# A change to a kernel

A Trainium2 kernel in raw Bass. Each change is traced through the code before it is run; then its result is given, and at the end why.

## The inputs

From the reference program:

~~~python
kernel_name = 'mk_decoder_postln_d1_seqx_r8_706f54'
~~~

The reference program's inputs, by name, type and shape:

~~~text
x: float32 [4, 512, 128]
ctx_1024: float32 [4, 77, 128]
L0_attn_W_in: float32 [642, 128]
L0_attn_conv_w: float32 [384, 1, 4]
L0_attn_conv_b: float32 [384]
L0_attn_A_log: float32 [2]
L0_attn_dt_bias: float32 [2]
L0_attn_D_skip: float32 [2]
L0_attn_W_out: float32 [128, 256]
L0_xattn_Wq: float32 [128, 128]
L0_xattn_bq: float32 [128]
L0_xattn_Wk: float32 [128, 128]
L0_xattn_bk: float32 [128]
L0_xattn_Wv: float32 [128, 128]
L0_xattn_bv: float32 [128]
L0_xattn_Wo: float32 [128, 128]
L0_xattn_bo: float32 [128]
L0_ffn_router_w: float32 [8, 128]
L0_ffn_w1: float32 [8, 256, 128]
L0_ffn_v1: float32 [8, 256, 128]
L0_ffn_w2: float32 [8, 256, 128]
~~~

## The kernel

This version passes the check below. Parts that the changes do not touch are left out, as marked.

~~~python
from contextlib import ExitStack
import numpy as np
import concourse.bass as bass
from concourse import mybir
F32 = mybir.dt.float32
F32R = mybir.dt.float32r
U32 = mybir.dt.uint32
ALU = mybir.AluOpType
ACT = mybir.ActivationFunctionType
AX = mybir.AxisListType
P = 128
NB, L, D = 4, 512, 128
NT = L // P
NS = 64
NC = 3
TAPS = 4
NH = 2
HA, DH, G, J = 16, 8, 4, 4
S = 77
E, FC = 8, 2
U = E * FC
EPS = 1e-5
UNDERFLOW = -110.0
LOG_TERMS = 8
SCALE = float(DH) ** -0.5
CW, CB, ALOG, DTB, DSK, BQ, BK = 0, 12, 15, 17, 19, 21, 25
NSMALL = 29
IDENT, TRI, LAST, ONES, MQ, MK, KEEP, IND, SELC, IOTA = 0, 128, 256, 384, 512, 513, 514, 515, 531, 539
NCST = 547
WZ, WX, WDT = 0, 256, 640
# ... lines 31 to 48 left out
def decoder_kernel(nc, x_feat, x_tok, ctx_feat, small, cst, bo_row, w_in, w_out, wq, wk, wv, wo,
                   router, w1, v1, w2, bv_row, out):
    with ExitStack() as ctx:
        def sb(name, shape, dt=F32):
            return ctx.enter_context(nc.sbuf_tensor(name, shape, dt))
        def sem(name):
            return ctx.enter_context(nc.semaphore(name))
# ... lines 56 to 73 left out
        ident = con[:, IDENT:IDENT + P]
# ... lines 75 to 93 left out
        xs = sb("xs", [P, NC, L])
# ... lines 95 to 98 left out
        res = [sb(f"res{k}", [P, NT, D]) for k in range(3)]
# ... lines 100 to 135 left out
        x1bo = res[0]
        def xtok(h, c):
            return raw[:, h, TAPS - 1 + c * P:TAPS - 1 + (c + 1) * P]
        F = [ctx.enter_context(nc.psum_tensor(f"front{i}", [P, 512], F32)) for i in range(4)]
        M = [ctx.enter_context(nc.psum_tensor(f"moe{i}", [P, 512], F32)) for i in range(3)]
        Y = ctx.enter_context(nc.psum_tensor("moe_y", [P, 512], F32))
        XB = (M[0], M[1], M[2])
        ZB = (M[0], M[1])
        CB = (M[2], F[1])
        KB = (M[0], M[1], M[2], Y)
        ld_x0, ld_x, ld_tok, ld_late, ld_ctx, ld_w, ld_c, ld_moe = (sem(n) for n in (
            "ld_x0", "ld_x", "ld_tok", "ld_late", "ld_ctx", "ld_w", "ld_c", "ld_moe"))
        c_low, stored = sem("c_low"), sem("stored")
# ... lines 149 to 165 left out
        def reach(eng, name, b, k, alone=False):
            if k <= 0:
                return
            v = counts[name] * b + k
            if not isinstance(v, int):
                if alone:
                    v = eng.to_reg(v)
                    eng.wait_ge(ld_c, 32)
                eng.wait_ge(done[name], v)
            elif v > 0:
                eng.wait_ge(done[name], v)
        def row(b):
            return bass.ds(b * L, L)
        block = ctx.enter_context(nc.Block())
        LAST_TAP = (2, 0, 1)
        AT_CONV, AT_SCAN, AT_GATE, AT_NORM, AT_QUERY, AT_MAX, AT_SCORE = (
            range(0, 3), range(3, 5), range(5, 7), range(7, 9), range(9, 10), range(10, 12), range(12, 16))
        def at_score(g):
            return AT_SCORE[2 * g:2 * g + 2]
        @block.sync
        def _(sp):
            sp.dma_start(win, w_in).then_inc(ld_w, 16)
            sp.dma_start(xf[:, 0:L], x_feat[:, 0:L]).then_inc(ld_x0, 16)
            sp.dma_start(con[:, :], cst).then_inc(ld_c, 16)
            sp.dma_start(sm[:, :], small).then_inc(ld_c, 16)
            sp.dma_start(xf[:, L:], x_feat[:, L:]).then_inc(ld_x, 16)
            sp.dma_start(cx, ctx_feat).then_inc(ld_ctx, 16)
            sp.dma_start(wqk[:, 1, :], wk).then_inc(ld_ctx, 16)
            sp.dma_start(wqk[:, 0, :], wq).then_inc(ld_ctx, 16)
            sp.dma_start(wvs[:, :], wv).then_inc(ld_ctx, 16)
            sp.dma_start(wout[:, :, :], w_out).then_inc(ld_late, 16)
            sp.dma_start(bo[:, :], bo_row).then_inc(ld_late, 16)
            sp.dma_start(bv[:, :], bv_row).then_inc(ld_late, 16)
            sp.dma_start(wos[:, :], wo).then_inc(ld_late, 16)
            sp.dma_start(wr[:, :], router).then_inc(ld_late, 16)
            sp.dma_start(w1s[:, 0, :], w1).then_inc(ld_moe, 16)
            sp.dma_start(w1s[:, 1, :], v1).then_inc(ld_moe, 16)
            sp.dma_start(w2s[:, :, :], w2).then_inc(ld_moe, 16)
            def load_tokens(b):
                reach(sp, "res0", b - 1, 1)
                sp.dma_start(xt[:, :, :], x_tok[:, b, :, :]).then_inc(ld_tok, 16)
            def lower_c(b):
                reach(sp, "csd_r", b - 1, 2)
                reach(sp, "gdot", b - 1, 1)
                reach(sp, "xs_r", b, 1)
                reach(sp, "pv", b - 1, 3)
                sp.dma_start(clow[:, :], xs[NS:P, 2, :]).then_inc(c_low, 16)
            def store(b):
                reach(sp, "norm2", b, 4)
                sp.dma_start(out[:, b, :, :], res[2][:, :, :]).then_inc(stored, 16)
            load_tokens(0)
            lower_c(0)
            with sp.Fori(1, NB) as b:
                load_tokens(b)
                lower_c(b)
                store(b - 1)
                total = sp.to_reg(16 * b)
                sp.wait_ge(ld_c, 32)
                sp.wait_ge(stored, total)
            store(NB - 1)
            sp.wait_ge(stored, 16 * NB)
        @block.tensor
        def _(pe):
            def split3(o, wH, wL, xH, xL, signal):
                pe.matmul(o, wH, xH, start=True, stop=False)
                pe.matmul(o, wH, xL, start=False, stop=False)
                pe.matmul(o, wL, xH, start=False, stop=True).then_inc(signal, 1)
# ... lines 233 to 238 left out
            def sums():
# ... lines 240 to 243 left out
                pe.matmul(F[2][:, 0:NB * NT * NH].rearrange("p (b c) -> p b c", b=NB), last,
                          sc[:, :, 0, :], start=True, stop=True).then_inc(su["end_p"], 1)
            def keys():
                pe.wait_ge(su["high"], 6)
                pe.wait_ge(su["low"], 6)
                pe.wait_ge(su["end_d"], 1)
                pe.wait_ge(su["total"], 1)
                for g in range(G):
                    split3(KB[g][:, 0:NB * S], wkH[:, g * P:(g + 1) * P], wkL[:, g * P:(g + 1) * P],
                           cxH, cxL, su["key_p"])
            def values_in():
# ... lines 255 to 258 left out
                mm.then_inc(su["val_p"], 1)
            def unit(m, u):
                e, f = divmod(u, FC)
                for which in range(2):
                    k = 2 * u + which
                    if k >= 3:
                        reach(pe, "moe_u" if (k - 3) % 2 == 0 else "moe_h", m, (k - 3) // 2 + 1)
                    w = slice(u * P, (u + 1) * P)
                    if k == 0:
                        reach(pe, "x2h", m, 1)
                    pe.matmul(M[k % 3][:, :], w1H[:, which, w], x2H[:, :], start=True, stop=False)
                    pe.matmul(M[k % 3][:, :], w1L[:, which, w], x2H[:, :], start=False, stop=False)
                    if k == 0:
                        reach(pe, "x2l", m, 1)
                    pe.matmul(M[k % 3][:, :], w1H[:, which, w], x2L[:, :], start=False, stop=True).then_inc(done["ab"], 1)
                if u >= 2:
                    down(m, u - 2)
            def down(m, u):
                if u == 0:
                    reach(pe, "lgv", m, 2)
                elif u % FC == 0:
                    reach(pe, "ye_r", m, u // FC)
                reach(pe, "moe_h", m, u + 1)
                for t in range(NT):
                    mm = pe.matmul(Y[:, t * D:(t + 1) * D], mt_h[:, u % 3, t * P:(t + 1) * P], w2s[:, u, :],
                                   start=(u % FC == 0 and t == 0), stop=(u % FC == FC - 1 and t == NT - 1))
                mm.then_inc(done["w2d"], 1)
            def logits(b):
                reach(pe, "x2c_r", b, 1)
                for t in range(NT):
                    mm = pe.matmul(Y[:, t * E:(t + 1) * E], x2c[:, t * P:(t + 1) * P], wr[:, :],
                                   start=True, stop=True)
                mm.then_inc(done["logit"], 1)
            def experts_end(m):
                down(m, U - 2)
                down(m, U - 1)
            def units(m, which):
                if m is not None:
                    for u in which:
                        unit(m, u)
            def columns(m):
                reach(pe, "norm1", m, 4)
                for t in range(NT):
                    mm = pe.transpose(F[0][:, t * P:(t + 1) * P], res[1][:, t, :], ident)
                mm.then_inc(done["x2T"], 1)
            def attention_out(b):
                reach(pe, "att_r", b, 1)
                for t in range(NT):
                    mm = pe.matmul(F[0][:, t * D:(t + 1) * D], att[:, t * P:(t + 1) * P], wos[:, :],
                                   start=True, stop=True)
                mm.then_inc(done["wo_d"], 1)
            def project(bank, b, col):
                split3(bank[:, :], winH[:, col:col + P], winL[:, col:col + P],
                       xfH[:, row(b)], xfL[:, row(b)], done["proj"])
            def project_x(b):
                for i in range(NC):
                    project(XB[i], b, WX + i * P)
            def project_z(b):
                for h in range(NH):
                    reach(pe, "tap0", b, h + 1)
                    project(ZB[h], b, WZ + h * P)
            def sums_as_rows(b, h):
                if h == 0:
                    reach(pe, "scb_r", b, 1)
                    reach(pe, "tap0", b, NC)
                for c in range(NT):
                    col = scb[:, 0, NH * c + h:NH * c + h + 1]
                    mm = pe.matmul(CB[h][:, c * P:(c + 1) * P], col.to_broadcast([P, P]), ident,
                                   start=True, stop=True)
                mm.then_inc(done["csb"], 1)
            def x_by_tokens(b, h):
                reach(pe, "xs_r", b, h + 2)
                if h == 1:
                    reach(pe, "x2l", b - 1, 1)
                for c in range(NT):
                    mm = pe.transpose(F[(3, 0)[h]][:, c * P:(c + 1) * P], xs[:, h, c * P:(c + 1) * P], ident)
                mm.then_inc(done["xtT"], 1)
            def scores(b, h):
                i = h % 2
                reach(pe, "prob", b, h - 1)
                pe.matmul(F[i][0:S, :], kst[:, h, :], qst[:, h // J, :], start=True, stop=False)
                pe.matmul(F[i][0:S, :], sel[:, h:h + 1].to_broadcast([P, S]), mt[:, :],
                          start=False, stop=True).then_inc(done["ksc"], 1)
            def values(b, g):
                reach(pe, "prob", b, J * g + J)
                if g == 0:
                    reach(pe, "copies", b, 8)
                for j in range(J):
                    mm = pe.matmul(F[3][32 * j:32 * j + 32, :], ones[:, 32 * g:32 * g + 32], pr[:, g % 2, j, :],
                                   start=(g == 0), stop=(g == G - 1))
                if g == G - 1:
                    mm.then_inc(done["psum"], 1)
                for j in range(J):
                    mm = pe.matmul(F[2][32 * j:32 * j + 32, :], vst[:, J * g + j, :], pr[:, g % 2, j, :],
                                   start=(g == 0), stop=(g == G - 1))
                mm.then_inc(done["pv"], 1)
            def second_half(m, b):
                if b is not None:
                    project_x(b)
                for h in range(HA // 2, HA):
                    scores(m, h)
                    g, j = divmod(h, J)
                    if j == J - 1:
                        values(m, g - 1)
                    if h == HA - 3 and b is not None:
                        project_z(b)
                        sums_as_rows(b, 0)
                values(m, G - 1)
            def front(b, m):
                if m is not None:
                    second_half(m, b)
                else:
                    project_x(b)
                    steps()
                    pe.wait_ge(su["zero"], 5)
                    pe.wait_ge(su["sel"], 1)
                    pe.wait_ge(su["dt_x"], 1)
                    project_z(b)
                    sums()
                    for h in range(NH):
                        sums_as_rows(b, h)
                if m is not None:
                    sums_as_rows(b, 1)
                    attention_out(m)
                else:
                    reach(pe, "gz_r", b, NH)
                x_by_tokens(b, 0)
                reach(pe, "dd_r", b, 8, alone=True)
                for c in range(NT - 1):
                    mm = pe.transpose(F[1][:, c * NS:(c + 1) * NS], xs[0:NS, 2, c * P:(c + 1) * P], ident[0:NS, 0:NS])
                mm.then_inc(done["btT"], 1)
                pe.wait_ge(c_low, 16 * (b + 1))
                for c in range(NT):
                    mm = pe.matmul(F[2][:, c * P:(c + 1) * P], xs[0:NS, 2, c * P:(c + 1) * P],
                                   clow[:, c * P:(c + 1) * P], start=True, stop=True)
                mm.then_inc(done["gdot"], 1)
                if m is not None:
                    columns(m)
                    reach(pe, "gz_r", b, NH)
                    unit(m, 0)
                    logits(m)
                x_by_tokens(b, 1)
                units(m, AT_CONV[1:])
                if m is None:
                    keys()
                units(m, AT_SCAN)
                reach(pe, "bw_r", b, 6)
                reach(pe, "xtok_r", b, 2)
                for h in range(NH):
                    for c in range(NT - 1):
                        mm = pe.matmul(F[(1, 3)[h]][0:NS, c * P:(c + 1) * P], bw[:, h, c, :],
                                       xtok(h, c), start=True, stop=True)
                    mm.then_inc(done["upd"], 1)
                for h in range(NH):
                    reach(pe, "m_r", b, h + 1)
                    reach(pe, "csd_r", b, h + 1)
                    for c in range(NT):
                        o = F[(0, 2)[h]][:, c * P:(c + 1) * P]
                        mm = pe.matmul(o, xtok(h, c), dd[:, h, c * P:(c + 1) * P],
                                       start=True, stop=(c == 0))
                        if c:
# ... lines 420 to 436 left out
                for t in range(NT):
                    mm = pe.transpose(F[3][:, t * P:(t + 1) * P], x1[:, t, :], ident)
                mm.then_inc(done["x1T"], 1)
                reach(pe, "x1h", b, 1)
                reach(pe, "x1l", b, 1)
                for g in range(G):
                    split3(F[g][:, :], wqH[:, g * P:(g + 1) * P], wqL[:, g * P:(g + 1) * P],
                           x1H[:, :], x1L[:, :], done["qdot"])
                units(m, AT_QUERY)
                reach(pe, "copies", b, 4)
                for i in range(NT * G):
                    t, g = divmod(i, G)
                    if i in (8, 12):
                        units(m, AT_MAX[i // 4 - 2:i // 4 - 1])
# ... lines 451 to 454 left out
                    pe.matmul(F[g][:, 0:J * S], qst[:, g, t * P:(t + 1) * P],
                              kst[:, J * g:J * g + J, :].rearrange("p j s -> p (j s)"),
                              start=True, stop=True).then_inc(done["tsc"], 1)
                reach(pe, "msplit", b, 3)
                for t in range(NT):
                    mm = pe.transpose(F[0][0:2 * HA, t * P:(t + 1) * P],
                                      smHL[:, t, :, :].rearrange("p k h -> p (k h)"), ident)
                mm.then_inc(done["mT"], 1)
                reach(pe, "mt_r", b, 1)
                for h in range(HA // 2):
                    scores(b, h)
                    g, j = divmod(h, J)
                    if j == 1:
                        units(m, at_score(g))
                values(b, 0)
                if m is not None:
                    experts_end(m)
            pe.wait_ge(ld_w, 16)
            pe.wait_ge(su["high"], 3)
            pe.wait_ge(su["low"], 3)
# ... lines 475 to 493 left out
        def _(act):
            def setup():
                act.wait_ge(ld_w, 16)
                act.activation(winH[:, WZ:WX], win[:, WZ:WX], ACT.Copy, scale=0.5).then_inc(su["high"], 1)
                act.activation(winH[:, WX:WDT], win[:, WX:WDT], ACT.Copy).then_inc(su["high"], 1)
                act.wait_ge(ld_x0, 16)
                act.activation(xfH[:, 0:L], xf[:, 0:L], ACT.Copy).then_inc(su["high"], 1)
                act.wait_ge(su["taps"], 1)
# ... lines 502 to 513 left out
            def sums():
# ... lines 515 to 519 left out
                act.wait_ge(su["low"], 6)
            def keys():
                for g in range(G):
                    act.wait_ge(su["key_p"], g + 1)
                    if g:
                        act.wait_ge(su["keyS"], g)
                    act.activation(k32, KB[g][:, 0:NB * S], ACT.Identity,
                                   bias=sm[:, BK + g:BK + g + 1]).then_inc(su["key32"], 1)
            def setup_experts():
                act.wait_ge(ld_moe, 48)
                act.activation(w1H[:, 0, :], w1s[:, 0, :], ACT.Copy, scale=0.5).then_inc(su["moeH"], 1)
                act.activation(w1H[:, 1, :], w1s[:, 1, :], ACT.Copy).then_inc(su["moeH"], 1)
                act.activation(w1s[:, 0, :], w1s[:, 0, :], ACT.Copy, scale=0.5).then_inc(su["moeH"], 1)
            def expert_out(m, e):
# ... lines 534 to 539 left out
                i.then_inc(done["ye_r"], 1)
            def unit(m, u):
                reach(act, "ab", m, 2 * u + 1)
                reach(act, "moe_h", m, u - 1)
                act.activation(mt_u[:, u % 2, :], M[2 * u % 3][:, :], ACT.Tanh).then_inc(done["tanh_m"], 1)
                if u >= 3 and u % 2 == 1:
                    expert_out(m, u // 2 - 1)
            def units(m, which):
                if m is not None:
                    for u in which:
                        unit(m, u)
            def experts_end(m):
                expert_out(m, E - 1)
            def columns(m):
                reach(act, "x2T", m, 1)
                act.activation(x2H[:, :], F[0][:, :], ACT.Copy).then_inc(done["x2h"], 1)
                act.copy(x2c[:, :], F[0][:, :]).then_inc(done["x2c_r"], 1)
            def router(m):
                reach(act, "lgv", m, 2)
                act.activation(lg[:, 1, :, :], lg[:, 0, :, :], ACT.Exp).then_inc(done["lexp"], 1)
# ... lines 560 to 567 left out
            def tap_before(b, i):
                reach(act, "raw_c", b, i + 1)
                act.activation(tap[:, i, :], raw[:, i, TAPS - 1:], ACT.Copy,
                               scale=cwh[:, TAPS * i + 2:TAPS * i + 3]).then_inc(done["tap_r"], 1)
            def probability(b, h):
                g, j = divmod(h, J)
                reach(act, "ksc", b, h + 1)
                if g >= 2 and j == 0:
                    reach(act, "pv", b, g - 1)
                act.activation(pr[0:S, g % 2, j, :], F[h % 2][0:S, :], ACT.Exp, scale=SCALE).then_inc(done["prob"], 1)
            def second_half(m, b):
                for h in range(HA // 2, HA):
                    k = h - HA // 2
                    if b is not None and k % 2 == 0 and k < 2 * NC:
                        taps_in(b, k // 2)
                    probability(m, h)
                    if b is not None and k % 2 == 0 and k:
                        tap_before(b, k // 2 - 1)
            def front(b, m):
                def decays(h):
                    reach(act, "scb_r", b, 1)
                    reach(act, "csb", b, h + 1)
                    reach(act, "csd_r", b - 1, 2)
                    reach(act, "pv", b - 1, 3)
                    act.activation(ecs[:, h, :], CB[h][0:NS, :], ACT.Exp).then_inc(done["ecs_r"], 1)
                    for c in range(NT):
                        act.activation(dd[:, h, c * P:(c + 1) * P], CB[h][:, c * P:(c + 1) * P], ACT.Relu,
                                       bias=scb[:, 0, NH * c + h:NH * c + h + 1], scale=-1.0).then_inc(done["dd_r"], 1)
                    reach(act, "dd_r", b, NT * (h + 1))
                    act.activation(dd[:, h, :], dd[:, h, :], ACT.Exp, scale=-1.0).then_inc(done["dec"], 1)
                def gate():
                    for h in range(NH):
                        reach(act, "proj", b, 4 + h)
                        reach(act, "gz_r", b - 1, 2)
                        act.activation(gz[:, h, :], ZB[h][:, :], ACT.Tanh).then_inc(done["tanh_z"], 1)
                def silu_x(k):
                    i = LAST_TAP[k]
                    reach(act, "conv", b, 4 + k)
                    act.activation(xs[:, i, :], acc[:, i, :], ACT.Tanh).then_inc(done["tanh_c"], 1)
                if m is not None:
                    second_half(m, b)
# ... lines 609 to 620 left out
                if m is not None:
                    silu_x(0)
                    decays(0)
                    decays(1)
                    silu_x(1)
                    gate()
                    silu_x(2)
                    columns(m)
                    units(m, AT_CONV[0:1])
                    router(m)
                units(m, AT_CONV[1:])
                for h in range(NH):
                    reach(act, "xtT", b, h + 1)
                    for c in range(NT):
                        i = act.mul(xtok(h, c), F[(3, 0)[h]][:, c * P:(c + 1) * P],
                                    scb[:, 1, NH * c + h:NH * c + h + 1])
                    i.then_inc(done["xtok_r"], 1)
                reach(act, "btT", b, 1)
                for h in range(NH):
                    for c in range(NT - 1):
                        act.mul(bw[:, h, c, :], F[1][:, c * NS:(c + 1) * NS],
                                scb[:, 2, NH * c + h:NH * c + h + 1]).then_inc(done["bw_r"], 1)
                units(m, AT_SCAN)
                if m is None:
                    keys()
                    setup_experts()
                units(m, AT_GATE)
                units(m, AT_NORM)
                reach(act, "x1T", b, 1)
                act.activation(x1H[:, :], F[3][:, :], ACT.Copy).then_inc(done["x1h"], 1)
                for g in range(G):
                    reach(act, "qdot", b, g + 1)
                    reach(act, "qst_r", b, g - 1)
                    act.activation(q32[:, g % 2, :], F[g][:, :], ACT.Identity,
                                   bias=sm[:, BQ + g:BQ + g + 1]).then_inc(done["q32_r"], 1)
                    act.activation(qst[:, g, :], F[g][:, :], ACT.Identity,
                                   bias=sm[:, BQ + g:BQ + g + 1]).then_inc(done["qh_r"], 1)
                units(m, AT_QUERY)
                units(m, AT_MAX)
                reach(act, "mT", b, 1)
                act.activation(mt[0:2 * HA, :], F[0][0:2 * HA, :], ACT.Copy).then_inc(done["mt_r"], 1)
                for h in range(HA // 2):
                    g, j = divmod(h, J)
                    probability(b, h)
                    if j == 1:
                        units(m, at_score(g))
                if m is not None:
                    experts_end(m)
            setup()
            front(0, None)
# ... lines 671 to 679 left out
        def _(dve):
            def f32(ap):
                return ap.bitcast(F32)
            def over(ap, n):
                return ap.unsqueeze(1).broadcast_to([ap.shape[0], n, ap.shape[1]])
# ... lines 685 to 687 left out
                def then(i):
                    i.then_inc(su["log1p"], 1)
                    steps[0] += 1
                    dve.wait_ge(su["log1p"], steps[0])
# ... lines 692 to 701 left out
            def setup():
                dve.wait_ge(su["high"], 2)
                dve.scalar_tensor_tensor(winL[:, WZ:WX], win[:, WZ:WX], 0.5, f32(winH[:, WZ:WX]),
                                         ALU.mult, ALU.subtract).then_inc(su["low"], 1)
                dve.tensor_tensor(winL[:, WX:WDT], win[:, WX:WDT], f32(winH[:, WX:WDT]), ALU.subtract).then_inc(su["low"], 1)
                dve.wait_ge(su["high"], 3)
                dve.tensor_tensor(xfL[:, 0:L], xf[:, 0:L], f32(xfH[:, 0:L]), ALU.subtract).then_inc(su["low"], 1)
                dve.wait_ge(ld_c, 32)
                dve.tensor_scalar(cwh[:, :], sm[:, CW:CW + NC * TAPS + NC], 0.5, None, ALU.mult).then_inc(su["taps"], 1)
                dve.wait_ge(su["zero"], 1)
# ... lines 712 to 739 left out
            def sums():
# ... lines 741 to 744 left out
                dve.tensor_tensor(sc[:, :, 2, :], F[2][:, 0:NB * NT * NH].rearrange("p (b c) -> p b c", b=NB),
                                  sc[:, :, 0, :], ALU.subtract).then_inc(su["end_d"], 1)
            def keys():
                for g in range(G):
                    dve.wait_ge(su["key32"], g + 1)
                    if g:
                        dve.wait_ge(su["key_in"], g)
                    dve.tensor_copy(kH, k32).then_inc(su["keyH"], 1)
                    dve.wait_ge(su["keyH"], g + 1)
                    dve.scalar_tensor_tensor(kst0, f32(kH), con[:, MK:MK + 1], k32,
                                             ALU.mult, ALU.add).then_inc(su["keyS"], 1)
                    dve.wait_ge(su["keyS"], g + 1)
                    dve.tensor_scalar(kc[:, :, g, :], kst0.rearrange("p (b s) -> p b s", b=NB),
                                      con[:, KEEP:KEEP + 1], None, ALU.mult).then_inc(su["key_in"], 1)
            def values_in():
                dve.wait_ge(su["val_p"], 1)
                dve.wait_ge(ld_late, 80)
                dve.tensor_tensor(vc[:, :, :], M[0][0:S, :].rearrange("p (b d) -> p b d", b=NB), over(bv[:, :], NB),
                                  ALU.add).then_inc(su["val_in"], 1)
            def unit(m, u):
                a, k = M[2 * u % 3], M[(2 * u + 1) % 3]
                reach(dve, "tanh_m", m, u + 1)
                dve.scalar_tensor_tensor(mt_u[:, u % 2, :], mt_u[:, u % 2, :], 1.0, a[:, :],
                                         ALU.add, ALU.mult).then_inc(done["moe_u"], 1)
                reach(dve, "moe_u", m, u + 1)
                reach(dve, "ab", m, 2 * u + 2)
                reach(dve, "w2d", m, u - 2)
                dve.tensor_tensor(mt_h[:, u % 3, :], mt_u[:, u % 2, :], k[:, :], ALU.mult).then_inc(done["moe_h"], 1)
            def units(m, which):
                if m is not None:
                    for u in which:
                        unit(m, u)
            def statistics(k, b):
                if k == 2:
                    reach(dve, "yadd", b, E)
                else:
                    reach(dve, f"res{k}", b, 1)
                for t in range(NT):
                    dve.bn_stats(bst[:, k, t, :], res[k][:, t, :]).then_inc(done[f"stat{k}"], 1)
                for t in range(NT):
                    reach(dve, f"stat{k}", b, t + 1, alone=True)
                    dve.bn_aggr(mv[:, k, t, :], bst[:, k, t, :]).then_inc(done[f"mv{k}"], 1)
            def normalise(k, b, out):
                reach(dve, f"mv{k}", b, NT)
                reach(dve, f"rstd{k}", b, 1)
                for t in range(NT):
                    dve.tensor_scalar(out[:, t, :], res[k][:, t, :], mv[:, k, t, 0:1], rstd[:, k, 1, t:t + 1],
                                      ALU.subtract, ALU.mult).then_inc(done[f"norm{k}"], 1)
            def front(b, m):
                def tap_one(i, k):
                    dve.scalar_tensor_tensor(acc[:, i, :], raw[:, i, k:k + L], cwh[:, TAPS * i + k:TAPS * i + k + 1],
                                             acc[:, i, :], ALU.mult, ALU.add).then_inc(done["conv"], 1)
                def gate():
                    for h in range(NH):
                        reach(dve, "tanh_z", b, h + 1)
                        dve.scalar_tensor_tensor(gz[:, h, :], gz[:, h, :], 1.0, ZB[h][:, :],
                                                 ALU.add, ALU.mult).then_inc(done["gz_r"], 1)
                def silu_x(k):
                    i = LAST_TAP[k]
                    reach(dve, "tanh_c", b, k + 1)
                    dve.scalar_tensor_tensor(xs[:, i, :], xs[:, i, :], 1.0, acc[:, i, :],
                                             ALU.add, ALU.mult).then_inc(done["xs_r"], 1)
# ... lines 807 to 822 left out
                else:
                    dve.wait_ge(c_low, 16 * b)
                    silu_x(0)
                    add_attention(m)
                    silu_x(1)
                    gate()
                    normalise(1, m, res[1])
                    silu_x(2)
                    low_columns(m)
                    router_logits(m)
                    unit(m, 0)
                units(m, AT_CONV[1:2])
                if m is not None:
                    router(m)
                units(m, AT_CONV[2:])
                reach(dve, "gdot", b, 1)
                for h in range(NH):
                    reach(dve, "mask_r", b, h + 1)
                    dve.tensor_tensor(dd[:, h, :], dd[:, h, :], F[2][:, :], ALU.mult).then_inc(done["m_r"], 1)
                units(m, AT_SCAN)
                for c in range(NT - 1):
                    for h in range(NH):
                        new = F[(1, 3)[h]][0:NS, c * P:(c + 1) * P]
# ... lines 846 to 851 left out
                                                         scb[0:NS, 3, NH * c + h:NH * c + h + 1], new,
                                                         ALU.mult, ALU.add)
                        i.then_inc(done["s_r"], 1)
                for h in range(NH):
                    reach(dve, "ydot", b, h + 1)
                    dve.scalar_tensor_tensor(y1[:, h, :], xs[:, h, :], sm[:, DSK + h:DSK + h + 1],
                                             F[(0, 2)[h]][:, :], ALU.mult, ALU.add).then_inc(done["y1_r"], 1)
                    reach(dve, "y1_r", b, h + 1)
# ... lines 860 to 869 left out
                if m is None:
                    values_in()
                normalise(0, b, x1)
                units(m, AT_NORM[1:])
                reach(dve, "x1h", b, 1)
                dve.tensor_tensor(x1L[:, :], F[3][:, :], f32(x1H[:, :]), ALU.subtract).then_inc(done["x1l"], 1)
                for g in range(G):
                    reach(dve, "qh_r", b, g + 1)
                    dve.scalar_tensor_tensor(qst[:, g, :], f32(qst[:, g, :]), con[:, MQ:MQ + 1], q32[:, g % 2, :],
                                             ALU.mult, ALU.add).then_inc(done["qst_r"], 1)
                units(m, AT_QUERY)
                for i in range(NT * G):
                    t, g = divmod(i, G)
                    if i == 12:
                        units(m, AT_MAX[0:1])
                    reach(dve, "tsc", b, i + 1)
                    dve.tensor_reduce(smax[:, t, J * g:J * g + J], F[g][:, 0:J * S].rearrange("p (j s) -> p j s", j=J),
                                      AX.X, ALU.max).then_inc(done["tmax"], 1)
                reach(dve, "tmax", b, NT * G)
                dve.tensor_copy(smH[:, :, :], smax[:, :, :]).then_inc(done["msplit"], 1)
                reach(dve, "msplit", b, 1)
                dve.tensor_copy(smHL[:, :, 0, :], f32(smH[:, :, :])).then_inc(done["msplit"], 1)
                dve.tensor_tensor(smHL[:, :, 1, :], smax[:, :, :], f32(smH[:, :, :]), ALU.subtract).then_inc(done["msplit"], 1)
                units(m, AT_MAX[1:])
                units(m, AT_SCORE)
                if m is None:
                    dve.wait_ge(su["moeH"], 3)
# ... lines 897 to 906 left out
            def add_attention(b):
                reach(dve, "wo_d", b, 1)
                reach(dve, "bo_r", b, 1)
                dve.tensor_tensor(res[1][:, :, :], F[0][:, :].rearrange("p (t d) -> p t d", t=NT),
                                  x1bo[:, :, :], ALU.add).then_inc(done["res1"], 1)
                statistics(1, b)
            def low_columns(b):
                reach(dve, "x2h", b, 1)
                reach(dve, "x2c_r", b, 1)
                dve.tensor_tensor(x2L[:, :], F[0][:, :], f32(x2H[:, :]), ALU.subtract).then_inc(done["x2l"], 1)
            def per_expert(ap):
                return ap.unsqueeze(2).broadcast_to([P, NT, E])
            def router_logits(b):
                logits = Y[:, 0:NT * E].rearrange("p (t e) -> p t e", t=NT)
                reach(dve, "logit", b, 1)
                dve.tensor_reduce(lmx[:, 0, :], logits, AX.X, ALU.max).then_inc(done["lgv"], 1)
                reach(dve, "lgv", b, 1)
                dve.tensor_tensor(lg[:, 0, :, :], logits, per_expert(lmx[:, 0, :]), ALU.subtract).then_inc(done["lgv"], 1)
            def router(b):
                step = [2]
                def then(i, alone=False):
                    i.then_inc(done["lgv"], 1)
                    step[0] += 1
                    reach(dve, "lgv", b, step[0], alone)
                reach(dve, "lexp", b, 1)
                then(dve.tensor_reduce(lmx[:, 1, :], lg[:, 1, :, :], AX.X, ALU.add))
                then(dve.reciprocal(lmx[:, 2, :], lmx[:, 1, :]))
                then(dve.tensor_tensor(lg[:, 2, :, :], lg[:, 1, :, :], per_expert(lmx[:, 2, :]), ALU.mult), alone=True)
                for t in range(NT):
                    dve.max(top[:, t, :], lg[:, 2, t, :]).then_inc(done["topv"], 1)
                for t in range(NT):
                    reach(dve, "topv", b, t + 1, alone=True)
                    dve.max_index(topi[:, t, :], top[:, t, :], lg[:, 2, t, :]).then_inc(done["topv"], 1)
                reach(dve, "topv", b, 2 * NT)
                then(dve.tensor_copy(topf[:, :, :], topi[:, :, :]))
                then(dve.tensor_tensor(lmx[:, 1, :], top[:, :, 0], top[:, :, 1], ALU.add))
                then(dve.reciprocal(lmx[:, 3, :], lmx[:, 1, :]))
                iota = con[:, IOTA:IOTA + E]
                iotas = over(iota, NT)
                then(dve.tensor_tensor(lg[:, 3, :, :], iotas, per_expert(topf[:, :, 0]), ALU.is_equal))
                then(dve.tensor_tensor(lg[:, 4, :, :], iotas, per_expert(topf[:, :, 1]), ALU.is_equal))
                then(dve.tensor_tensor(lg[:, 3, :, :], lg[:, 3, :, :], lg[:, 4, :, :], ALU.add))
                then(dve.tensor_tensor(lg[:, 4, :, :], lg[:, 2, :, :], lg[:, 3, :, :], ALU.mult))
                then(dve.tensor_tensor(lg[:, 5, :, :], lg[:, 4, :, :], per_expert(lmx[:, 3, :]), ALU.mult))
# ... lines 951 to 965 left out
        def _(pool):
            def setup():
                pool.memset(half[:, :], -0.5).then_inc(su["half"], 1)
                pool.memset(raw[:, :, 0:TAPS - 1], 0.0).then_inc(su["zero"], 1)
                pool.memset(kst[:, :, :].bitcast(F32), 0.0).then_inc(su["zero"], 1)
                pool.memset(vst[:, :, :], 0.0).then_inc(su["zero"], 1)
                pool.memset(mt[:, :].bitcast(F32), 0.0).then_inc(su["zero"], 1)
                pool.wait_ge(su["zero"], 4)
                pool.memset(pr[64:P, :, :, :], 0.0).then_inc(su["zero"], 1)
                pool.wait_ge(su["zero"], 5)
                pool.wait_ge(ld_c, 32)
                pool.tensor_copy(sel[:, :], con[:, IND:IND + HA + E]).then_inc(su["sel"], 1)
            def setup_experts():
                pool.wait_ge(su["moeH"], 2)
                pool.tensor_tensor(w1L[:, 1, :], w1s[:, 1, :], w1H[:, 1, :].bitcast(F32), ALU.subtract).then_inc(su["moeLv"], 1)
            def tap_adds(b):
                for i in range(NC):
                    reach(pool, "tap_r", b, i + 1)
                    pool.tensor_tensor(acc[:, i, 1:], acc[:, i, 1:], tap[:, i, 0:L - 1], ALU.add).then_inc(done["tap_add"], 1)
            def static_copies(b):
                if isinstance(b, int):
                    pool.wait_ge(su["key_in"], G)
                    pool.wait_ge(su["val_in"], 1)
                    pool.wait_ge(su["zero"], 3)
                    pool.wait_ge(done["rstd0"], 1)
                else:
                    reach(pool, "pv", b - 1, G)
                    reach(pool, "scb_r", b, 1)
                for j in range(J):
                    reach(pool, "copies", b, j)
                    rows = slice(32 * j, 32 * j + 32)
                    pool.tensor_copy(kst[rows, j:HA:J, :], kc[rows, b, :, :]).then_inc(done["copies"], 1)
                reach(pool, "copies", b, J)
                for g in range(G):
                    pool.tensor_copy(vst[0:S, J * g:J * g + J, DH * g:DH * g + DH],
                                     vc[:, b, 32 * g:32 * g + 32].rearrange("p (j d) -> p j d", j=J)).then_inc(done["copies"], 1)
            def expert_add(m, e):
# ... lines 1003 to 1008 left out
                pool.tensor_tensor(res[2][:, :, :], ye[:, e % 2, :].rearrange("p (t d) -> p t d", t=NT),
                                   res[1 if e == 0 else 2][:, :, :], ALU.add).then_inc(done["yadd"], 1)
            def unit(m, u):
                if u >= 4 and u % 2 == 0:
                    expert_add(m, u // 2 - 2)
            def experts_end(m):
                expert_add(m, E - 2)
                expert_add(m, E - 1)
                deviation(2, m)
            def units(m, which):
                if m is not None:
                    for u in which:
                        unit(m, u)
# ... lines 1022 to 1026 left out
            def front(b, m):
                if m is None:
                    tap_adds(b)
                    pool.wait_ge(su["end_exp"], 1)
                    pool.wait_ge(su["total"], 1)
                    pool.wait_ge(ld_late, 80)
                pool.tensor_copy(scb[:, :, :], sc[:, b, :, :]).then_inc(done["scb_r"], 1)
                if m is not None:
                    tap_adds(b)
                for h in range(NH):
                    reach(pool, "dec", b, h + 1)
                    dd_h = dd[:, h, :].rearrange("p (c q) -> p c q", c=NT)
                    pool.tensor_tensor(dd_h, dd_h, tri.unsqueeze(1).broadcast_to([P, NT, P]), ALU.mult).then_inc(done["mask_r"], 1)
                    if h == 0 and m is not None:
                        deviation(1, m)
                pool.wait_ge(c_low, 16 * (b + 1))
                for h in range(NH):
                    reach(pool, "ecs_r", b, h + 1)
                    pool.tensor_tensor(ecs[:, h, :], clow[:, :], ecs[:, h, :], ALU.mult).then_inc(done["csd_r"], 1)
                units(m, AT_CONV)
                if m is not None:
                    static_copies(b)
                units(m, AT_SCAN)
                units(m, AT_GATE)
                deviation(0, b)
                if m is None:
                    static_copies(b)
                units(m, AT_NORM)
                reach(pool, "norm0", b, NT)
                pool.tensor_tensor(x1bo[:, :, :], x1[:, :, :], bo[:, :].unsqueeze(1).broadcast_to([P, NT, D]),
                                   ALU.add).then_inc(done["bo_r"], 1)
                if m is None:
                    setup_experts()
                units(m, AT_QUERY)
                units(m, AT_MAX)
                units(m, AT_SCORE)
                if m is not None:
                    experts_end(m)
            setup()
            front(0, None)
# ... lines 1067 to 1072 left out
def kernel(**inputs):
# ... lines 1074 to 1110 left out
    args = {k: nc.dram_tensor(k, v.shape, mybir.dt.from_np(v.dtype), kind="ExternalInput").ap()
            for k, v in arrays.items()}
    out = nc.dram_tensor("out", (P, NB, NT, D), F32, kind="ExternalOutput").ap()
# ... lines 1114 to 1117 left out
~~~

## The check

Each version is built for the chip and then run in the instruction-level simulator with its race detector on. The run must end, and the outputs must be finite and agree with the reference within bounds. A version can fail by a data race, a semaphore race, a deadlock, NaN or inf, wrong values, a read of memory that it has not written, or a refusal by the build. The simulator fills memory that was never written with NaN and refuses most reads of bytes that still belong to an earlier tile.

## Change 1, to the kernel above

~~~diff
--- before.py
+++ after.py
@@ -142,6 +142,7 @@
         XB = (M[0], M[1], M[2])
         ZB = (M[0], M[1])
         CB = (M[2], F[1])
+        TB = (F[3], M[2])
         KB = (M[0], M[1], M[2], Y)
         ld_x0, ld_x, ld_tok, ld_late, ld_ctx, ld_w, ld_c, ld_moe = (sem(n) for n in (
             "ld_x0", "ld_x", "ld_tok", "ld_late", "ld_ctx", "ld_w", "ld_c", "ld_moe"))
@@ -178,10 +179,11 @@
             return bass.ds(b * L, L)
         block = ctx.enter_context(nc.Block())
         LAST_TAP = (2, 0, 1)
-        AT_CONV, AT_SCAN, AT_GATE, AT_NORM, AT_QUERY, AT_MAX, AT_SCORE = (
-            range(0, 3), range(3, 5), range(5, 7), range(7, 9), range(9, 10), range(10, 12), range(12, 16))
-        def at_score(g):
-            return AT_SCORE[2 * g:2 * g + 2]
+        AT_COLUMNS, AT_SCAN, AT_GATE, AT_NORM, AT_QUERY, AT_MAX, AT_SPLIT, AT_ROWS, AT_SCORE = (
+            range(0, 3), range(3, 5), range(5, 7), range(7, 8), range(8, 9), range(9, 11), range(11, 12),
+            range(12, 13), range(13, 16))
+        def at_score(h):
+            return {1: AT_SCORE[0:1], 3: AT_SCORE[1:2], 5: AT_SCORE[2:3]}.get(h, ())
         @block.sync
         def _(sp):
             sp.dma_start(win, w_in).then_inc(ld_w, 16)
@@ -329,9 +331,9 @@
             def x_by_tokens(b, h):
                 reach(pe, "xs_r", b, h + 2)
                 if h == 1:
-                    reach(pe, "x2l", b - 1, 1)
+                    reach(pe, "dd_r", b, 4)
                 for c in range(NT):
-                    mm = pe.transpose(F[(3, 0)[h]][:, c * P:(c + 1) * P], xs[:, h, c * P:(c + 1) * P], ident)
+                    mm = pe.transpose(TB[h][:, c * P:(c + 1) * P], xs[:, h, c * P:(c + 1) * P], ident)
                 mm.then_inc(done["xtT"], 1)
             def scores(b, h):
                 i = h % 2
@@ -355,15 +357,18 @@
             def second_half(m, b):
                 if b is not None:
                     project_x(b)
+                values(m, 0)
                 for h in range(HA // 2, HA):
                     scores(m, h)
                     g, j = divmod(h, J)
                     if j == J - 1:
                         values(m, g - 1)
                     if h == HA - 3 and b is not None:
-                        project_z(b)
                         sums_as_rows(b, 0)
                 values(m, G - 1)
+                if b is not None:
+                    sums_as_rows(b, 1)
+                    project_z(b)
             def front(b, m):
                 if m is not None:
                     second_half(m, b)
@@ -378,11 +383,9 @@
                     for h in range(NH):
                         sums_as_rows(b, h)
                 if m is not None:
-                    sums_as_rows(b, 1)
                     attention_out(m)
-                else:
-                    reach(pe, "gz_r", b, NH)
-                x_by_tokens(b, 0)
+                for h in range(NH):
+                    x_by_tokens(b, h)
                 reach(pe, "dd_r", b, 8, alone=True)
                 for c in range(NT - 1):
                     mm = pe.transpose(F[1][:, c * NS:(c + 1) * NS], xs[0:NS, 2, c * P:(c + 1) * P], ident[0:NS, 0:NS])
@@ -394,14 +397,6 @@
                 mm.then_inc(done["gdot"], 1)
                 if m is not None:
                     columns(m)
-                    reach(pe, "gz_r", b, NH)
-                    unit(m, 0)
-                    logits(m)
-                x_by_tokens(b, 1)
-                units(m, AT_CONV[1:])
-                if m is None:
-                    keys()
-                units(m, AT_SCAN)
                 reach(pe, "bw_r", b, 6)
                 reach(pe, "xtok_r", b, 2)
                 for h in range(NH):
@@ -409,6 +404,14 @@
                         mm = pe.matmul(F[(1, 3)[h]][0:NS, c * P:(c + 1) * P], bw[:, h, c, :],
                                        xtok(h, c), start=True, stop=True)
                     mm.then_inc(done["upd"], 1)
+                reach(pe, "gz_r", b, NH)
+                if m is None:
+                    keys()
+                else:
+                    unit(m, 0)
+                    logits(m)
+                units(m, AT_COLUMNS[1:])
+                units(m, AT_SCAN)
                 for h in range(NH):
                     reach(pe, "m_r", b, h + 1)
                     reach(pe, "csd_r", b, h + 1)
@@ -437,12 +440,12 @@
                 for t in range(NT):
                     mm = pe.transpose(F[3][:, t * P:(t + 1) * P], x1[:, t, :], ident)
                 mm.then_inc(done["x1T"], 1)
+                units(m, AT_QUERY)
                 reach(pe, "x1h", b, 1)
                 reach(pe, "x1l", b, 1)
                 for g in range(G):
                     split3(F[g][:, :], wqH[:, g * P:(g + 1) * P], wqL[:, g * P:(g + 1) * P],
                            x1H[:, :], x1L[:, :], done["qdot"])
-                units(m, AT_QUERY)
                 reach(pe, "copies", b, 4)
                 for i in range(NT * G):
                     t, g = divmod(i, G)
@@ -455,20 +458,19 @@
                     pe.matmul(F[g][:, 0:J * S], qst[:, g, t * P:(t + 1) * P],
                               kst[:, J * g:J * g + J, :].rearrange("p j s -> p (j s)"),
                               start=True, stop=True).then_inc(done["tsc"], 1)
+                units(m, AT_SPLIT)
                 reach(pe, "msplit", b, 3)
                 for t in range(NT):
                     mm = pe.transpose(F[0][0:2 * HA, t * P:(t + 1) * P],
                                       smHL[:, t, :, :].rearrange("p k h -> p (k h)"), ident)
                 mm.then_inc(done["mT"], 1)
+                units(m, AT_ROWS)
                 reach(pe, "mt_r", b, 1)
                 for h in range(HA // 2):
                     scores(b, h)
-                    g, j = divmod(h, J)
-                    if j == 1:
-                        units(m, at_score(g))
-                values(b, 0)
-                if m is not None:
-                    experts_end(m)
+                    units(m, at_score(h))
+                    if h >= HA // 2 - 2 and m is not None:
+                        down(m, U + h - HA // 2)
             pe.wait_ge(ld_w, 16)
             pe.wait_ge(su["high"], 3)
             pe.wait_ge(su["low"], 3)
@@ -623,16 +625,12 @@
                     decays(0)
                     decays(1)
                     silu_x(1)
+                    silu_x(2)
                     gate()
-                    silu_x(2)
-                    columns(m)
-                    units(m, AT_CONV[0:1])
-                    router(m)
-                units(m, AT_CONV[1:])
                 for h in range(NH):
                     reach(act, "xtT", b, h + 1)
                     for c in range(NT):
-                        i = act.mul(xtok(h, c), F[(3, 0)[h]][:, c * P:(c + 1) * P],
+                        i = act.mul(xtok(h, c), TB[h][:, c * P:(c + 1) * P],
                                     scb[:, 1, NH * c + h:NH * c + h + 1])
                     i.then_inc(done["xtok_r"], 1)
                 reach(act, "btT", b, 1)
@@ -640,6 +638,11 @@
                     for c in range(NT - 1):
                         act.mul(bw[:, h, c, :], F[1][:, c * NS:(c + 1) * NS],
                                 scb[:, 2, NH * c + h:NH * c + h + 1]).then_inc(done["bw_r"], 1)
+                if m is not None:
+                    columns(m)
+                    units(m, AT_COLUMNS[0:1])
+                    router(m)
+                units(m, AT_COLUMNS[1:])
                 units(m, AT_SCAN)
                 if m is None:
                     keys()
@@ -648,6 +651,7 @@
                 units(m, AT_NORM)
                 reach(act, "x1T", b, 1)
                 act.activation(x1H[:, :], F[3][:, :], ACT.Copy).then_inc(done["x1h"], 1)
+                units(m, AT_QUERY)
                 for g in range(G):
                     reach(act, "qdot", b, g + 1)
                     reach(act, "qst_r", b, g - 1)
@@ -655,15 +659,14 @@
                                    bias=sm[:, BQ + g:BQ + g + 1]).then_inc(done["q32_r"], 1)
                     act.activation(qst[:, g, :], F[g][:, :], ACT.Identity,
                                    bias=sm[:, BQ + g:BQ + g + 1]).then_inc(done["qh_r"], 1)
-                units(m, AT_QUERY)
                 units(m, AT_MAX)
+                units(m, AT_SPLIT)
                 reach(act, "mT", b, 1)
                 act.activation(mt[0:2 * HA, :], F[0][0:2 * HA, :], ACT.Copy).then_inc(done["mt_r"], 1)
+                units(m, AT_ROWS)
                 for h in range(HA // 2):
-                    g, j = divmod(h, J)
                     probability(b, h)
-                    if j == 1:
-                        units(m, at_score(g))
+                    units(m, at_score(h))
                 if m is not None:
                     experts_end(m)
             setup()
@@ -825,21 +828,18 @@
                     silu_x(0)
                     add_attention(m)
                     silu_x(1)
+                    silu_x(2)
+                    normalise(1, m, res[1])
                     gate()
-                    normalise(1, m, res[1])
-                    silu_x(2)
-                    low_columns(m)
-                    router_logits(m)
-                    unit(m, 0)
-                units(m, AT_CONV[1:2])
-                if m is not None:
-                    router(m)
-                units(m, AT_CONV[2:])
                 reach(dve, "gdot", b, 1)
                 for h in range(NH):
                     reach(dve, "mask_r", b, h + 1)
                     dve.tensor_tensor(dd[:, h, :], dd[:, h, :], F[2][:, :], ALU.mult).then_inc(done["m_r"], 1)
-                units(m, AT_SCAN)
+                if m is not None:
+                    low_columns(m)
+                    router_logits(m)
+                    unit(m, 0)
+                units(m, AT_COLUMNS[1:])
                 for c in range(NT - 1):
                     for h in range(NH):
                         new = F[(1, 3)[h]][0:NS, c * P:(c + 1) * P]
@@ -852,6 +852,9 @@
                                                          scb[0:NS, 3, NH * c + h:NH * c + h + 1], new,
                                                          ALU.mult, ALU.add)
                         i.then_inc(done["s_r"], 1)
+                if m is not None:
+                    router(m)
+                units(m, AT_SCAN)
                 for h in range(NH):
                     reach(dve, "ydot", b, h + 1)
                     dve.scalar_tensor_tensor(y1[:, h, :], xs[:, h, :], sm[:, DSK + h:DSK + h + 1],
@@ -873,15 +876,15 @@
                 units(m, AT_NORM[1:])
                 reach(dve, "x1h", b, 1)
                 dve.tensor_tensor(x1L[:, :], F[3][:, :], f32(x1H[:, :]), ALU.subtract).then_inc(done["x1l"], 1)
+                units(m, AT_QUERY)
                 for g in range(G):
                     reach(dve, "qh_r", b, g + 1)
                     dve.scalar_tensor_tensor(qst[:, g, :], f32(qst[:, g, :]), con[:, MQ:MQ + 1], q32[:, g % 2, :],
                                              ALU.mult, ALU.add).then_inc(done["qst_r"], 1)
-                units(m, AT_QUERY)
                 for i in range(NT * G):
                     t, g = divmod(i, G)
-                    if i == 12:
-                        units(m, AT_MAX[0:1])
+                    if i in (8, 12):
+                        units(m, AT_MAX[i // 4 - 2:i // 4 - 1])
                     reach(dve, "tsc", b, i + 1)
                     dve.tensor_reduce(smax[:, t, J * g:J * g + J], F[g][:, 0:J * S].rearrange("p (j s) -> p j s", j=J),
                                       AX.X, ALU.max).then_inc(done["tmax"], 1)
@@ -890,7 +893,8 @@
                 reach(dve, "msplit", b, 1)
                 dve.tensor_copy(smHL[:, :, 0, :], f32(smH[:, :, :])).then_inc(done["msplit"], 1)
                 dve.tensor_tensor(smHL[:, :, 1, :], smax[:, :, :], f32(smH[:, :, :]), ALU.subtract).then_inc(done["msplit"], 1)
-                units(m, AT_MAX[1:])
+                units(m, AT_SPLIT)
+                units(m, AT_ROWS)
                 units(m, AT_SCORE)
                 if m is None:
                     dve.wait_ge(su["moeH"], 3)
@@ -1043,7 +1047,7 @@
                 for h in range(NH):
                     reach(pool, "ecs_r", b, h + 1)
                     pool.tensor_tensor(ecs[:, h, :], clow[:, :], ecs[:, h, :], ALU.mult).then_inc(done["csd_r"], 1)
-                units(m, AT_CONV)
+                units(m, AT_COLUMNS)
                 if m is not None:
                     static_copies(b)
                 units(m, AT_SCAN)
@@ -1059,6 +1063,8 @@
                     setup_experts()
                 units(m, AT_QUERY)
                 units(m, AT_MAX)
+                units(m, AT_SPLIT)
+                units(m, AT_ROWS)
                 units(m, AT_SCORE)
                 if m is not None:
                     experts_end(m)
~~~

### Trace

1. Hunks in order.
- `TB = (F[3], M[2])` is a new name over existing PSUM banks.
- The unit schedule becomes COLUMNS 0-2, SCAN 3-4, GATE 5-6, NORM 7, QUERY 8, MAX 9-10, SPLIT 11, ROWS 12, SCORE 13-15. `at_score(h)` maps h=1, 3, 5 to one unit each.
- `x_by_tokens(b, 1)` moves from F[0] to M[2]; its wait on `x2l` of b-1 becomes `dd_r` 4 of b.
- `second_half` (PE) gains `values(m, 0)`; `sums_as_rows(b, 1)` and `project_z(b)` go to its end.
- PE front: both token transposes come early, the `upd` matmuls precede `gz_r`, `keys`, `unit(m, 0)` and `logits`. QUERY moves before `x1h`. Units 11 and 12 sit around the `mT` transpose, and the last two `down` calls sit at h=6, 7.
- ACT: `silu_x(2)` precedes `gate`; `xtok` and `bw` precede `columns`, unit 0 and `router`.
- DVE: `gate` follows `normalise(1, ...)`, the F[2] product precedes `low_columns`, and `router` follows the `s_r` loop. Unit 9 moves to i=8 and unit 10 to i=12.
- Pool: `expert_add(m, 2)` moves behind `bo_r`; SPLIT and ROWS are added.

2. M[2] as a transpose target. Its earlier uses are `XB[2]`, then `CB[0]`. `sums_as_rows(b, 0)` waits `tap0` NC=3 before overwriting the projection. ACT reads `CB[0]` with the `ecs` Exp and then four Relus, each incrementing `dd_r`. The wait `reach(pe, "dd_r", b, 4)` covers the fourth Relu of h=0: value 4 at b=0, 12 at b=1, 28 at b=3, given eight per batch. The `ecs` read is earlier on ACT, which the Trainium skill's PSUM page calls a strict FIFO. All four F32 transposes fill [128, 512], one bank, which is legal for PE.

3. Can M[2] be overwritten before ACT's `act.mul(xtok(h, c), TB[h]...)` ends? The next writers are `unit(m, 1)` (k=2, no `moe` wait since k<3) and, at b=0, `keys` through `KB[2]`. Both now come after `reach(pe, "xtok_r", b, 2)`, signalled by the last multiply of h=1. That line answers it. M[0] and M[1] hold ZB; `reach(pe, "gz_r", b, NH)` stands directly before `keys` and `unit(m, 0)`.

4. The removed `x2l` wait guarded F[0]. Who writes F[0] after `columns(m)` now? The y matmul for h=0. Before it PE issues `unit(m, 0)`, with waits on `x2h` and `x2l`, and `logits`, with `x2c_r`; all three readers of F[0] have finished. In the other direction, `columns` waits `norm1` 4, which follows `res1`, the read of the attention output in F[0]. At m None there is no `columns`.

5. F[1] and F[3]. `sums_as_rows(b, 1)` writes F[1] after `values(m, 3)`, whose wait is `prob` 4*3+4=16, so ACT has read scores 15 out of F[1]. The `btT` transposes wait `dd_r` 8, hence after `CB[1]`. The `upd` matmuls into F[1] and F[3] wait `bw_r` 6 and `xtok_r` 2. From there to DVE's `s_r` loop, the newly interposed units touch only M and Y. F[3] takes the first transposes after `attention_out`, which waits `att_r`. `divide` is left out, so its exact PSUM reads are not visible, but that order is as before.

6. `values(b, 0)` leaving the end of `front`. It used to wait `copies` 8 before `project_x` of the next batch. Does project_x(1) now overwrite M[0] while DVE still runs `values_in`? At b=0 Pool's copies begin after `pool.wait_ge(su["val_in"], 1)`, and PE already waits `copies` 4 before the score maxima. The read of M[0] is over. For later batches `down(m, 15)` waits `moe_h` 16, so every M bank has been read before `project_x`. ACT's probability 8 waits `pv` 1 before refilling `pr` slot 0; PE issues `values(m, 0)` and scores 8 without needing it. The accumulations in F[2] and F[3] start at g=0 and meet no foreign matmul before g=3. The final call with b None still executes `values(m, 0)`.

7. Deadlock in the first part for b=1, m=0. PE's `project_z` needs only `tap0`; ACT's `decays(1)` needs `csb` 2, which comes just before it. `attention_out` feeds DVE's `add_attention`, then `silu_x(1)` and `silu_x(2)` give `xs_r` 2 and 3, and both transposes run. `normalise(1, ...)` needs Pool's `deviation(1, m)`, behind `dec` 1. PE reaches `columns`; ACT's gate needs `proj` 4, 5, already issued, then xtok and bw proceed without DVE's later work. So `upd` runs, then ACT `columns`, DVE `low_columns`, PE unit 0, `logits`. ACT's router waits `lgv` 2, issued by DVE before unit 0. No cycle is formed.

8. Units 1-4. DVE runs 1 and 2, then `s_r` and `router`, then 3 and 4. PE unit 3 needs `moe_h` 2 and `moe_u` 3, both from units up to 2. `down(m, 0)` waits `lgv` 2 before replacing logits in Y. ACT unit 3 then `expert_out(m, 0)`; its waits are partly left out. If it needs final gate weights, `router` depends on `lexp`, earlier on ACT, and on `upd`, besides DVE's units 1 and 2 before it, so it completes. PE unit 4's `down(2)` waits `ye_r` 1, which follows.

9. Units 8-12. PE unit 8 needs `moe_h` 7, `moe_u` 8 and `ye_r` 3, all from units up to 7. ACT does x1H first and DVE x1L first, so PE's following waits are fed. PE unit 9 needs `moe_u` 9 (unit 8 on DVE, before the qst loop). Unit 10 at i=12 needs `moe_u` 10, and DVE has run unit 9 at i=8. Unit 11 needs `moe_u` 11 from DVE's i=12. ACT runs unit 11 before waiting `mT`; DVE finishes `msplit` 3 before unit 11. PE unit 12 needs `moe_u` 12, obtainable before `mt_r`; ACT gives `mt_r` before its own unit 12.

10. Units 13-15. They follow scores 1, 3, 5 on PE and probabilities 1, 3, 5 on ACT. `unit(m, 15)` does `down` 13; h=6 gives U+6-8=14 and h=7 gives 15, so each slice is downed once. `expert_out(6)` in ACT unit 15 needs down 13, issued there; `down(14)` needs `ye_r` 7, the same output. Scores 6 wait `prob` 5, already earlier on ACT. Pool adds 2 at unit 8, 3 at 10, 4 at 12, 5 at 14, then 6 and 7. The two `ye` slots stay fed: add 2 depends on `norm0`, which DVE gives before unit 8.

11. The b=0 path. `keys` now follows `upd`; ACT's `keys` already followed bw, and `upd` waits only on ACT. The place of DVE's call to `keys` is left out, but nothing PE awaits before its own `keys` lies later than `gate` on the printed DVE path. Whether left-out lines name `AT_CONV`, or slice `AT_NORM` unevenly, is not visible. The printed `AT_NORM[1:]` becomes empty, consistent with a first slice in the unseen part.

12. Weighing: no printed line leaves a bank, count or wait open. The riskiest new access is M[2] holding transposed tokens; `dd_r` 4 opens it and `xtok_r` 2 closes it. What remains is SBUF aliasing and left-out unit placement. The forecast is a pass.

Verdict before the run: it passes the check (chance of passing: 83 in 100).

### Result

The version passed the check.

## Why change 1 passed

A near version failed with a data race:

~~~text
PsumBankConflict: PSUM bank conflict (core 0): Activation READ(moe2) and the earlier PE WRITE(moe2) both use PSUM bank 6, partitions 0-31, and nothing orders them: the earlier instruction is PE instruction #49 and engine Activation is only synchronized with PE instructions through #37.
Prior Instruction I-185 :  PE Matmult out=[dt.float32@moe2_set+384:[[512, 128], [1, 128]]] in=[dt.float32@con_set:[[547, 128], [1, 128]], dt.float32@xs_set+896:[[1536, 128], [1, 128]]] start_tensor_calc=True stop_tensor_calc=True is_transpose=True tile_size=(128, 128) tile_position=(0, 0)  update:S[xtT]++1
[cut]
~~~

From that version to this one:

~~~diff
--- before.py
+++ after.py
@@ -331,4 +331,6 @@
             def x_by_tokens(b, h):
                 reach(pe, "xs_r", b, h + 2)
+                if h == 1:
+                    reach(pe, "dd_r", b, 4)
                 for c in range(NT):
                     mm = pe.transpose(TB[h][:, c * P:(c + 1) * P], xs[:, h, c * P:(c + 1) * P], ident)
~~~

The place most easily broken is bank M[2], where `CB = (M[2], F[1])` and `TB = (F[3], M[2])` overlap. `sums_as_rows(b, 0)` puts rows there; ACT's `decays(0)` reads them with one Exp and four Relus, the Relus raising `dd_r` to 8b + 4. The h=1 transposes then overwrite the bank. `reach(pe, "dd_r", b, 4)` holds PE until the fourth Relu of h=0 has signalled.

The near version lacked only that wait and its `if h == 1:`. Its message names the PE write as the transpose into `moe2_set+384` from `xs_set+896`, which is 512 + 384: h=1, c=3, raising `xtT`. The other party is an Activation read of moe2, likely a `decays(0)` read, since the `xtok` multiplies wait on `xtT`. Counting back from PE #49 over eight transposes and the four matmuls of `sums_as_rows(0, 1)` gives #37, the last matmul of `sums_as_rows(0, 0)`, so the clash fits b=0. `xs_r` comes from DVE and covers an ACT read only through `tanh_c`: on the printed path with m not None, `xs_r` 3 follows ACT's `silu_x(2)`, which stands after both `decays`, but at b=0 the ACT order is left out and the message shows that `xs_r` did not cover the read.

The rule comes from the message and from the Trainium skill's PSUM page: two engines may not touch one bank and quadrant unordered; the chip raises an error rather than arbitrating. In the kernel before the change the h=1 transposes used F[0], and the next writers of M[2], `keys` or `unit(m, 1)`, came after `reach(pe, "dd_r", b, 8, alone=True)`.

The trace in hindsight. The forecast was right. Step 2 decided it: it named the wait that the near version lacked, and its values 4, 12 and 28 recount as 8b + 4. Step 1 has one slip, "unit 10 to i=12": unit 10 already stood there, since `AT_MAX` was `range(10, 12)` and `AT_MAX[0:1]` ran at i == 12; only unit 9 moved. It does not touch the verdict. Steps 5, 8 and 11 rest partly on left-out lines, as does step 2 for b=0, where ACT's decays are not printed. The pass settles, for the simulator, the doubts of step 11 about `AT_CONV`, the slices of `AT_NORM` and the place of DVE's `keys`.

To carry over. When a PSUM result is moved to another bank, list the last readers of that bank on every engine and find the wait on the writer that covers them; a wait for the new operand, such as `xs_r`, frees the bank only where it follows those reads on every path, the first batch included.
